# A change to a kernel

A Trainium2 kernel in raw Bass. Each change is traced through the code before it is run; then its result is given, and at the end why.

## The inputs

From the reference program:

~~~python
kernel_name = 'mk_vit_tower_d1_tok_img256_r4_f95d22'
~~~

The reference program's inputs, by name, type and shape:

~~~text
x: float32 [4, 64, 64, 64]
L0_tok_qkv_w: float32 [192, 64]
L0_tok_qkv_b: float32 [192]
L0_tok_proj_w: float32 [64, 64]
L0_tok_proj_b: float32 [64]
L0_attn_in_W: float32 [128, 64]
L0_attn_in_b: float32 [128]
L0_attn_A_W: float32 [2, 128, 128]
L0_attn_B_W: float32 [2, 128, 128]
L0_attn_B_b: float32 [2, 128]
L0_attn_C_W: float32 [2, 128, 128]
L0_attn_C_b: float32 [2, 128]
L0_attn_D_W: float32 [2, 128, 128]
L0_attn_D_b: float32 [2, 128]
L0_attn_ln_w: float32 [2, 128]
L0_attn_ln_b: float32 [2, 128]
L0_attn_out_W: float32 [64, 128]
L0_attn_out_b: float32 [64]
L0_ffn_route_id: int32 [64]
L0_ffn_Wi: float32 [128, 64]
L0_ffn_bi: float32 [128]
L0_ffn_Wr: float32 [2, 16, 128, 128]
L0_ffn_br: float32 [2, 16, 128]
L0_ffn_Ws: float32 [2, 1, 128, 128]
L0_ffn_bs: float32 [2, 1, 128]
L0_ffn_Wo: float32 [64, 128]
L0_ffn_bo: float32 [64]
~~~

## The kernel

This version passes the check below. Parts that the changes do not touch are left out, as marked.

~~~python
import numpy as np
import concourse.bass as bass
from concourse import mybir
from contextlib import ExitStack
class Names:
    pass
BATCH, ROWS, COLS, FEAT = 4, 64, 64, 64
HALF = 2
BROWS = (BATCH // HALF) * ROWS
WIN = 8
NPOS = WIN * WIN
HEADS, HD = 8, 8
PAIRS = (BROWS // WIN) * (COLS // WIN)
TILES = BROWS // WIN
PPT = PAIRS // TILES
HID = 128
LAYERS = 2
EXPERTS = 16
# ... lines 19 to 21 left out
SEGS = 64
SEG = BATCH * ROWS * COLS // SEGS
# ... lines 24 to 28 left out
C_MASK = C_STACK + NPOS
C_COSQ = C_MASK + HEADS
C_SINQ, C_COSK, C_SINK = C_COSQ + 64, C_COSQ + 128, C_COSQ + 192
C_END = C_COSQ + 256
def shape_constants():
# ... lines 34 to 46 left out
    pos = np.arange(NPOS)
# ... lines 48 to 54 left out
    c[:, C_COSK:C_COSK + 64] = cos
    c[:, C_SINK:C_SINK + 64] = sin
    return c
(W_Q, W_K, W_V, W_PROJ, W_FIN0, W_FIN1, W_OUT0, W_OUT1, W_FOUT, W_IN, W_A0, W_A1, W_B0, W_B1, W_C0, W_C1,
 W_D0, W_D1, W_S0, W_S1) = range(20)
NW = 20
(V_BQ, V_BK, V_BV, V_PROJ, V_IN, V_BB0, V_BB1, V_CB0, V_CB1, V_DB0, V_DB1, V_LW0, V_LW1, V_LB0, V_LB1,
 V_OUT, V_FI, V_BO, V_BS0, V_BS1, V_BR) = range(21)
NV = V_BR + LAYERS * EXPERTS
(D_PROJ, D_C0, D_C1, D_B1, D_OUT) = range(5)
def at_least(eng, sem, count):
    if isinstance(count, int) and count <= 0:
        return
    eng.wait_ge(sem, count)
# ... lines 69 to 76 left out
def within(t, count):
    return not isinstance(t, int) or 0 <= t < count
def stand_apart(eng, sem):
    eng.sem_inc(sem, 1)
def program(nc, a, out):
    F32, I32 = mybir.dt.float32, mybir.dt.int32
    ctx = ExitStack()
    with ctx:
        def sb(name, shape, dt=F32):
            return ctx.enter_context(nc.sbuf_tensor(name, shape, dt))
        def sem(name):
            return ctx.enter_context(nc.semaphore(name))
        m = Names()
        m.nc, m.a, m.out, m.sem, m.F32, m.I32 = nc, a, out, sem, F32, I32
# ... lines 91 to 93 left out
        m.wt = sb("wt", [128, NW, 128])
        m.experts = sb("experts", [128, LAYERS, EXPERTS + 1, HID + 1])
        m.route = sb("route", [1, SEGS], I32)
        m.entry = sb("entry", [128, BATCH, ROWS + 1])
        m.vec = sb("vec", [128, 64])
# ... lines 99 to 107 left out
        m.ring = sb("ring", [128, 2, NT])
        m.warm = m.ring[:, 0, :].rearrange("p (k n) -> p k n", n=CHUNKS)
        m.gap = m.ring[:, 1, 0:CHUNKS]
# ... lines 111 to 117 left out
        for layer in range(LAYERS):
            recurrence(m, layer)
            mix_and_norm(m, layer)
# ... lines 121 to 124 left out
def prepare(m, B):
    a, sem, ALU = m.a, m.sem, m.ALU
    m.rows = m.ring[0:64, 0, 0:128]
    ident = m.const[:, C_IDENT:C_IDENT + 128]
    zeroed, const_in, attn_in, vec_in = (sem(n) for n in ("zeroed", "const_in", "attn_in", "vec_in"))
    turned, taken, small, small_out = (sem(n) for n in ("turned", "taken", "small", "small_out"))
    m.x_ready = [sem(f"at_x_ready{n}") for n in range(2)]
    with m.nc.Block() as block:
        @block.sync
        def _(sp):
# ... lines 135 to 137 left out
            for p in range(HALF):
                half = slice(64 * p, 64 * p + 64)
                sp.dma_start(m.wt[half, W_Q:W_V + 1, half], a["L0_tok_qkv_w"].rearrange("(n r) c -> r n c", n=3))\
                    .then_inc(attn_in, 16)
                sp.dma_start(m.wt[half, W_PROJ, half], a["L0_tok_proj_w"]).then_inc(attn_in, 16)
# ... lines 143 to 153 left out
        def _(pe):
            pe.wait_ge(const_in, 16)
            pe.wait_ge(attn_in, 16 * 2 * HALF)
            for n, w in enumerate((W_Q, W_K, W_V, W_PROJ)):
                last = pe.transpose(m.bank[0][:, 128 * n:128 * n + 128], m.wt[:, w, :], ident)
            last.then_inc(turned, 1)
            pe.wait_ge(vec_in, 16 * 2 * HALF)
            pe.matmul(m.bank[2][:, 0:64], m.rows, ident[0:64, 0:64], start=True, stop=True).then_inc(small, 1)
            pe.wait_ge(taken, 1)
            pe.wait_ge(small_out, 1)
            product_sums(m, pe, m.bank[3], (D_PROJ,)).then_inc(small, 1)
        @block.vector
        def _(dve):
            dve.memset(m.wt[:, 0:W_IN, :], 0.0).then_inc(zeroed, 1)
            dve.memset(m.rows, 0.0).then_inc(zeroed, 1)
            dve.memset(m.entry[:, :, 0:1], 0.0)
            dve.memset(B.q_bd[:, :, :, :], 0.0)
            dve.memset(B.o_bd[:, :, :], 0.0)
            dve.memset(B.v_aug[:, :, :, :, :], 0.0).then_inc(zeroed, 1)
            dve.wait_ge(zeroed, 3)
            v_heads = B.v_aug.rearrange("p a b (c k) d -> p (a b) c k d", k=2)
            for k in range(2):
                dve.memset(v_heads[64 * k:64 * k + 64, :, :, k, HD], 1.0)
            dve.wait_ge(const_in, 16)
            for n, c in enumerate((C_MEAN64, C_MEAN128)):
                dve.tensor_copy(m.mean_r[:, n, :], m.const[:, c:c + 128])
            dve.wait_ge(turned, 1)
            dve.tensor_copy(m.wt[:, W_Q:W_PROJ + 1, :].rearrange("p n c -> p (n c)"), m.bank[0][:, :]).then_inc(taken, 1)
            dve.wait_ge(small, 1)
            dve.tensor_copy(m.vec[:, :], m.bank[2][:, 0:64]).then_inc(small_out, 1)
            dve.wait_ge(small, 2)
            dve.tensor_copy(m.dvec[:, D_PROJ:D_PROJ + 1], m.bank[3][:, D_PROJ:D_PROJ + 1])
def load_x(m, B, sp, t, par):
    for p in range(HALF):
        src = m.a["x"][2 * p:2 * p + 2].rearrange("b r c f -> (b r c) f")[bass.ds(t * NT, NT), :]
        sp.dma_start(B.x_tok[:, par, :, p, :], src.rearrange("(n q) f -> q n f", q=128)).then_inc(m.x_ready[par], 16)
def load_rest(m, sp):
    a = m.a
    m.rest_in, m.n_rest = m.sem("rest_in"), 0
    m.route_raw = m.ring[0:1, 1, 0:SEGS].bitcast(m.I32)
    def load(dst, src):
        sp.dma_start(dst, src).then_inc(m.rest_in, 16)
        m.n_rest += 16
    for p in range(HALF):
        half = slice(64 * p, 64 * p + 64)
        load(m.rows[V_OUT:V_OUT + 1, half], row_of(a["L0_attn_out_b"]))
        load(m.rows[V_BO:V_BO + 1, half], row_of(a["L0_ffn_bo"]))
        load(m.wt[:, W_IN, half], a["L0_attn_in_W"])
        load(m.wt[:, W_FIN0 + p, half], a["L0_ffn_Wi"])
        load(m.wt[half, W_OUT0 + p, :], a["L0_attn_out_W"])
    load(m.wt[0:FEAT, W_FOUT, :], a["L0_ffn_Wo"])
    for slot, name in ((W_A0, "A_W"), (W_B0, "B_W"), (W_C0, "C_W"), (W_D0, "D_W")):
        load(m.wt[:, slot:slot + LAYERS, :], a["L0_attn_" + name].rearrange("l h d -> h l d"))
    load(m.wt[:, W_S0:W_S0 + LAYERS, :], a["L0_ffn_Ws"].rearrange("l s h d -> h (l s) d"))
    for row, name in ((V_IN, "L0_attn_in_b"), (V_FI, "L0_ffn_bi")):
        load(m.rows[row:row + 1, :], row_of(a[name]))
    for row, name in ((V_BB0, "B_b"), (V_CB0, "C_b"), (V_DB0, "D_b"), (V_LW0, "ln_w"), (V_LB0, "ln_b")):
        load(m.rows[row:row + LAYERS, :], a["L0_attn_" + name])
    load(m.rows[V_BS0:V_BS0 + LAYERS, :], a["L0_ffn_bs"].rearrange("l s h -> (l s) h"))
    load(m.rows[V_BR:V_BR + LAYERS * EXPERTS, :], a["L0_ffn_br"].rearrange("l e h -> (l e) h"))
    load(m.route_raw, row_of(a["L0_ffn_route_id"]))
# ... lines 215 to 222 stand in the diff
    NGW = len(jobs) // 4
    with m.nc.Block() as block:
        @block.tensor
        def _(pe):
            pe.wait_ge(m.rest_in, m.n_rest)
            pe.matmul(m.bank[NGW][:, 0:64], m.rows, ident[0:64, 0:64], start=True, stop=True).then_inc(small, 1)
            for g in range(NGW):
                for n, (w, mv, plus) in enumerate(jobs[4 * g:4 * g + 4]):
                    dst = m.bank[g][:, 128 * n:128 * n + 128]
                    if mv is ident and not plus:
                        last = pe.transpose(dst, w, ident)
                        continue
                    last = pe.matmul(dst, w, mv, start=True, stop=not plus)
                    if plus:
                        last = pe.matmul(dst, ident, mv, start=False, stop=True)
                last.then_inc(turned, 1)
            pe.wait_ge(small_out, 1)
            pe.wait_ge(weights, NGW)
            product_sums(m, pe, m.bank[NGW + 1], (D_C0, D_C1, D_B1, D_OUT)).then_inc(small, 1)
        @block.scalar
        def _(act):
            for g in range(NGW):
                act.wait_ge(turned, g + 1)
                at = W_FIN0 + 4 * g
                act.activation(m.wt[:, at:at + 4, :].rearrange("p n c -> p (n c)"), m.bank[g][:, :], ACT.Copy)\
                    .then_inc(weights, 1)
        @block.vector
# ... lines 250 to 282 stand in the diff
    w = lambda n: m.wt[:, n, :]
    sums = {D_PROJ: [(ident, v(V_PROJ)), (w(W_PROJ), v(V_BV))],
            D_C0: [(cent, v(V_CB0)), (cent, v(V_DB0))],
            D_C1: [(cent, v(V_CB1)), (cent, v(V_DB1)), (w(W_D1), v(V_LB0))],
            D_B1: [(ident, v(V_BB1)), (w(W_B1), v(V_LB0))],
            D_OUT: [(ident, v(V_OUT)), (w(W_OUT0), v(V_LB1)), (w(W_OUT1), v(V_LB1))]}
    for d in which:
        for k, (x, y) in enumerate(sums[d]):
            last = pe.matmul(bank[:, d:d + 1], x, y, start=(k == 0), stop=(k == len(sums[d]) - 1))
    return last
def attention_buffers(m):
    B = Names()
    B.x_tok = m.big1[:, 0:2 * NT].rearrange("p (s n h f) -> p s n h f", s=2, h=HALF, f=FEAT)
    cur = [0]
    def buf(*shape):
        n = int(np.prod(shape))
        v = m.big2[:, cur[0]:cur[0] + n]
        cur[0] += n
        assert cur[0] <= CHUNKS * COLS
        if len(shape) == 1:
            return v
        names = "abcde"[:len(shape)]
        return v.rearrange("p (" + " ".join(names) + ") -> p " + " ".join(names),
                           **{c: s for c, s in zip(names, shape)})
    B.x_now = buf(2, PPT, 2, NPOS)
    B.rot = buf(4, NT)
    B.q_bd = buf(2, PPT, 128)
    B.k_rot = buf(2, PPT, NPOS)
    B.k_mask = buf(4, HEADS, NPOS)
    B.shifted = buf(2, HEADS, NPOS)
    B.probs = buf(2, NT)
    B.probs_t = buf(2, 4, 128)
    B.v_aug = buf(2, PPT * HALF, HEADS, HD + 1)
    B.top = buf(2, HEADS)
    B.inv = buf(4, HEADS)
    B.o_bd = buf(PPT, 128)
    B.o_t = buf(NT)
    return B
def window_attention(m, B):
    nc, sem, ALU, ACT, AX = m.nc, m.sem, m.ALU, m.ACT, m.AX
    x_now, rot, q_bd, k_rot, k_mask, shifted = B.x_now, B.rot, B.q_bd, B.k_rot, B.k_mask, B.shifted
    probs, probs_t, v_aug, top, inv, o_bd, o_t = B.probs, B.probs_t, B.v_aug, B.top, B.inv, B.o_bd, B.o_t
    b_s, b_pt, b_o, b_h = m.bank[0:2], m.bank[2:4], m.bank[4:6], m.bank[7]
    first_banks = (m.bank[6], b_s[0], b_o[1], b_h)
    bo_psum = [b[:, :].rearrange("p (n s) -> p n s", s=256) for b in b_o]
    cst = lambda c, n: m.const[:, c:c + n]
    table = lambda c: cst(c, NPOS).unsqueeze(1).broadcast_to([128, PPT, NPOS])
    x_ready = m.x_ready
    experts_in = [sem(f"experts_in{l}") for l in range(LAYERS)]
    S = Names()
    S.turned, S.added = sem("at_experts_turned"), sem("at_experts_added")
    S.x_turned, S.x_placed, S.x_placed_too = (sem("at_" + n) for n in ("x_turned", "x_placed", "x_placed_too"))
    b_e = (*b_s, m.bank[6])
    fours = [(l, e) for l in range(LAYERS) for e in range(0, EXPERTS, 4)]
    S.x_mm, S.copied, S.v_copied = (sem("at_" + n) for n in ("x_mm", "copied", "v_copied"))
    S.swapped, S.sin_done, S.cos_done = (sem("at_" + n) for n in ("swapped", "sin_done", "cos_done"))
    S.q_ready, S.krot, S.kmask, S.scores, S.maxed = (sem("at_" + n) for n in ("q_ready", "krot", "kmask", "scores", "maxed"))
    S.shifted, S.probs, S.pt, S.pt_copied, S.av = (sem("at_" + n) for n in ("shifted", "probs", "pt", "pt_copied", "av"))
    S.inv, S.normed, S.ot, S.ot_copied, S.proj = (sem("at_" + n) for n in ("inv", "normed", "ot", "ot_copied", "proj"))
    S.h, = (sem("at_" + n) for n in ("h",))
    def over_tiles(eng, tile):
        tile(0, 0, "first")
        tile(1, 1, "mid")
        tile(2, 0, "mid")
        with eng.Fori(1, (TILES - 2) // 2) as u:
            tile(u * 2 + 1, 1, "mid")
            tile(u * 2 + 2, 0, "mid")
        tile(TILES - 1, (TILES - 1) % 2, "last")
        tile(TILES, TILES % 2, "drain")
    def flags(kind):
        return kind != "drain", kind in ("first", "mid"), kind != "first"
    with nc.Block() as block:
        @block.tensor
        def _(pe):
            def turn_x(t, par):
                at_least(pe, x_ready[par], (t - par) * 16 + 32)
                if isinstance(t, int) and t == 1:
                    pe.wait_ge(S.v_copied, 4)
                at_least(pe, S.h, t - 2)
                for n in range(4):
                    last = pe.transpose(b_h[:, 128 * n:128 * n + 128],
                                        B.x_tok[:, par, n, :, :].rearrange("p h f -> p (h f)"), cst(C_IDENT, 128))
                last.then_inc(S.x_turned, 1)
            def product(t, par, n):
                first = isinstance(t, int) and t == 0
                b_x = first_banks[n] if first else m.bank[6]
                if n == 0:
                    at_least(pe, S.x_placed, t + 1)
                if n == 2:
                    at_least(pe, S.x_placed_too, t + 1)
                if not first:
                    if n == 0:
                        at_least(pe, S.v_copied, t * 4)
                    elif n < 3:
                        at_least(pe, S.copied, t * 2 + n)
                    else:
                        at_least(pe, S.v_copied, t * 4 + 2)
                if n < 2:
                    pe.matmul(b_x[:, :], m.wt[:, (W_Q, W_K)[n], :], x_now[:, par, :, 0, :],
                              start=True, stop=True).then_inc(S.x_mm, 1)
                else:
                    for k in range(4):
                        pr = 4 * (n - 2) + k
                        tok = x_now[:, par, pr, :, :].rearrange("p a n -> p (a n)")
                        last = pe.matmul(b_x[:, 128 * k:128 * k + 128], tok, m.wt[:, W_V, :], start=True, stop=True)
                    last.then_inc(S.x_mm, 1)
# ... lines 389 to 393 left out
            def turn_experts(groups):
                for g in groups:
# ... lines 396 to 401 left out
                    for n in range(4):
                        last = pe.transpose(b_e[g % 3][:, 128 * n:128 * n + 128], m.experts[:, l, e + n, 0:HID],
                                            cst(C_IDENT, 128))
                    last.then_inc(S.turned, 1)
            def tile(t, par, kind):
                now, nxt, prev = flags(kind)
                for j in range(PPT):
# ... lines 409 to 416 left out
                    if prev and j == 4:
                        at_least(pe, S.normed, t * 8)
                        at_least(pe, S.h, t - 1)
                        for pr in range(PPT):
                            last = pe.matmul(b_h[:, NPOS * pr:NPOS * (pr + 1)], o_bd[:, pr, :], cst(C_STACK, NPOS),
# ... lines 422 to 444 left out
                    if prev and j == 6:
                        at_least(pe, S.ot_copied, t)
                        pe.matmul(b_h[:, :], m.wt[:, W_PROJ, :], o_t, start=True, stop=True).then_inc(S.proj, 1)
# ... lines 448 to 458 left out
        def _(dve):
# ... lines 460 to 463 left out
            def sin_term(t, n):
                dve.wait_ge(S.copied, t * 2 + n + 1)
                stand_apart(dve, m.apart)
                dve.stream_shuffle(rot[:, 2 * n + 1, :], rot[:, 2 * n, :], [f ^ 1 for f in range(32)])\
                    .then_inc(S.swapped, 1)
                dve.wait_ge(S.swapped, t * 2 + n + 1)
                term = rot[:, 2 * n + 1, :].rearrange("p (w n) -> p w n", n=NPOS)
                dve.tensor_tensor(term, term, table((C_SINQ, C_SINK)[n]), ALU.mult).then_inc(S.sin_done, 1)
            def tile(t, par, kind):
                now, nxt, prev = flags(kind)
                for j in range(PPT):
                    i = t * PPT + j
                    if now:
                        at_least(dve, S.scores, i + 1)
                        at_least(dve, S.shifted, i - 1)
                        sc = b_s[j % 2][:, :].rearrange("p (h n) -> p h n", n=NPOS)
                        dve.tensor_reduce(top[:, j % 2, :], sc, AX.X, ALU.max).then_inc(S.maxed, 1)
                        dve.wait_ge(S.maxed, i + 1)
                        at_least(dve, S.probs, i - 1)
                        dve.tensor_tensor(shifted[:, j % 2], sc, top[:, j % 2, :].unsqueeze(2)
                                          .broadcast_to([128, HEADS, NPOS]), ALU.subtract).then_inc(S.shifted, 1)
                    if (now and j in (4, 6)) or (prev and j in (0, 2)):
                        jj = (j - 4) % PPT
                        b = (jj // 2) % 2
                        n0 = t * 8 + (j - 4)
                        at_least(dve, S.av, i - 2)
                        if jj == 0:
                            at_least(dve, S.ot, t)
                        halves = [(slice(64 * p, 64 * p + 64), slice(72 * p, 72 * p + 72)) for p in range(HALF)]
                        outs = [bo_psum[b][s, :, c].rearrange("p n (h d) -> p n h d", d=HD + 1) for s, c in halves]
                        for p, (s, c) in enumerate(halves):
                            dve.reciprocal(inv[s, 2 * b:2 * b + 2, :], outs[p][:, :, :, HD]).then_inc(S.inv, 1)
                        for p, (s, c) in enumerate(halves):
                            dve.wait_ge(S.inv, n0 + 1 + p)
                            dve.tensor_tensor(
                                o_bd[s, jj:jj + 2, 64 * p:64 * p + 64].rearrange("p n (h d) -> p n h d", d=HD),
                                outs[p][:, :, :, 0:HD],
                                inv[s, 2 * b:2 * b + 2, :].unsqueeze(3).broadcast_to([64, 2, HEADS, HD]),
                                ALU.mult).then_inc(S.normed, 1)
                    if nxt and j == 0:
                        place_x(t + 1, 1 - par)
                    if nxt and j in (2, 3):
                        sin_term(t + 1, j - 2)
                    if kind == "drain" and j == 3:
                        for g, (l, e) in enumerate(fours):
                            dve.wait_ge(S.turned, g + 1)
                            dve.tensor_copy(m.experts[:, l, e:e + 4, 0:HID],
                                            b_e[g % 3][:, :].rearrange("p (n c) -> p n c", c=128)).then_inc(S.added, 1)
            place_x(0, 0)
            for n in range(2):
                sin_term(0, n)
            over_tiles(dve, tile)
        @block.scalar
        def _(act):
            def place_x(t, par):
                act.wait_ge(S.x_placed, t + 1)
                act.activation(x_now[:, par, :, 1, :], x_now[:, par, :, 0, :], ACT.Copy).then_inc(S.x_placed_too, 1)
            def qk_copy(t, n):
                b_x = first_banks[n] if isinstance(t, int) and t == 0 else m.bank[6]
                at_least(act, S.x_mm, t * 4 + 1 + n)
                at_least(act, S.krot if n else S.q_ready, t if n else t * 2)
                act.activation(rot[:, 2 * n, :], b_x[:, :], ACT.Identity, bias=m.vec[:, V_BQ + n:V_BQ + n + 1])\
                    .then_inc(S.copied, 1)
            def v_copy(t, par, n):
                at_least(act, S.x_mm, t * 4 + 3 + n)
                b_x = first_banks[2 + n] if isinstance(t, int) and t == 0 else m.bank[6]
                at_least(act, S.av, t * PPT - PPT)
                src = b_x[:, :].rearrange("p (a c k d) -> p a c k d", a=8, c=4, k=2)
                dst = v_aug[:, par, 8 * n:8 * n + 8, :, :].rearrange("p a (c k) d -> p a c k d", k=2)
                for k in range(2):
                    s = slice(64 * k, 64 * k + 64)
                    act.activation(dst[s, :, :, k, 0:HD], src[s, :, :, k, :], ACT.Copy).then_inc(S.v_copied, 1)
            def tile(t, par, kind):
                now, nxt, prev = flags(kind)
                for j in range(PPT):
                    i = t * PPT + j
                    if now:
                        at_least(act, S.shifted, i + 1)
                        at_least(act, S.pt, i - 1)
                        act.activation(probs[:, j % 2, :], shifted[:, j % 2].rearrange("p h n -> p (h n)"),
                                       ACT.Exp).then_inc(S.probs, 1)
                    if (now and j >= 1) or (prev and j < 1):
                        at_least(act, S.pt, i)
                        at_least(act, S.av, i - 2)
                        act.activation(probs_t[:, (j + 1) % 2].rearrange("p c n -> p (c n)"),
                                       b_pt[(j + 1) % 2][:, :], ACT.Copy).then_inc(S.pt_copied, 1)
                    if nxt and j == 0:
                        place_x(t + 1, 1 - par)
                    if nxt and j in (1, 2):
                        qk_copy(t + 1, j - 1)
                    if nxt and j in (4, 5):
                        v_copy(t + 1, 1 - par, j - 4)
                    if prev and j == 5:
                        at_least(act, S.ot, t)
                        at_least(act, S.proj, t - 1)
                        act.activation(o_t, b_h[:, :], ACT.Copy).then_inc(S.ot_copied, 1)
                    if prev and j == 7:
                        at_least(act, S.proj, t)
                        act.activation(m.h[:, bass.ds(t * WIN - WIN, WIN), :].rearrange("p i (w j) -> p w i j", j=WIN),
                                       b_h[:, :].rearrange("p (w i j) -> p w i j", w=WIN, j=WIN),
                                       ACT.Identity, bias=m.dvec[:, D_PROJ:D_PROJ + 1]).then_inc(S.h, 1)
            place_x(0, 0)
            for n in range(2):
                qk_copy(0, n)
            for n in range(2):
                v_copy(0, 0, n)
            over_tiles(act, tile)
        @block.gpsimd
        def _(pool):
            def mask(i, par, jj):
                at_least(pool, S.scores, i - 3)
                pool.tensor_tensor(k_mask[:, jj % 4], k_rot[:, par, jj, :].unsqueeze(1).broadcast_to([128, HEADS, NPOS]),
                                   cst(C_MASK, HEADS).unsqueeze(2).broadcast_to([128, HEADS, NPOS]),
                                   ALU.mult).then_inc(S.kmask, 1)
            def cos_term(t, n):
                pool.wait_ge(S.swapped, t * 2 + n + 1)
                term = rot[:, 2 * n, :].rearrange("p (w n) -> p w n", n=NPOS)
                pool.tensor_tensor(term, term, table((C_COSQ, C_COSK)[n]), ALU.mult).then_inc(S.cos_done, 1)
            def add_q(t, par):
                pool.wait_ge(S.cos_done, t * 2 + 1)
                pool.wait_ge(S.sin_done, t * 2 + 1)
                at_least(pool, S.scores, t * PPT - PPT)
                at_least(pool, S.kmask, t * PPT - 2)
                for p in range(HALF):
                    s = slice(64 * p, 64 * p + 64)
                    at_least(pool, S.q_ready, t * 2 + p)
                    pool.tensor_tensor(q_bd[s, par, :, 64 * p:64 * p + 64],
                                       rot[s, 0, :].rearrange("p (w n) -> p w n", n=NPOS),
                                       rot[s, 1, :].rearrange("p (w n) -> p w n", n=NPOS), ALU.add).then_inc(S.q_ready, 1)
                at_least(pool, S.q_ready, t * 2 + 2)
            def add_k(t, par):
                pool.wait_ge(S.cos_done, t * 2 + 2)
                pool.wait_ge(S.sin_done, t * 2 + 2)
                at_least(pool, S.kmask, t * PPT - PPT)
                pool.tensor_tensor(k_rot[:, par].rearrange("p w n -> p (w n)"), rot[:, 2, :], rot[:, 3, :],
                                   ALU.add).then_inc(S.krot, 1)
                pool.wait_ge(S.krot, t + 1)
            def tile(t, par, kind):
                now, nxt, prev = flags(kind)
                for j in range(PPT):
                    i = t * PPT + j
                    if nxt and j == 3:
                        cos_term(t + 1, 0)
                        add_q(t + 1, 1 - par)
                    if nxt and j == PPT - 3:
                        cos_term(t + 1, 1)
                        add_k(t + 1, 1 - par)
                    if now and j < PPT - 3:
                        mask(i + 3, par, j + 3)
                    elif nxt:
                        mask(i + 3, 1 - par, j + 3 - PPT)
            cos_term(0, 0)
            add_q(0, 0)
            cos_term(0, 1)
            add_k(0, 0)
            for jj in range(3):
                mask(jj, 0, jj)
            over_tiles(pool, tile)
        @block.sync
        def _(sp):
            load_rest(m, sp)
            for l in range(LAYERS):
                sp.dma_start(m.experts[:, l, 0:EXPERTS, 0:HID], m.a["L0_ffn_Wr"][l].rearrange("e h d -> h e d"))\
                    .then_inc(experts_in[l], 16)
            with sp.Fori(1, TILES // 2) as k:
                for par in range(2):
                    t = k * 2 + par
                    sp.wait_ge(S.x_turned, t - 1)
                    stand_apart(sp, m.apart)
                    load_x(m, B, sp, t, par)
def mean_product(m, pe, bank, which, slot):
    for n in range(2):
        last = pe.matmul(bank, m.mean_r[:, which, :], m.halves[:, n, slot, :], start=(n == 0), stop=(n == 1))
    return last
def norm_and_project(m, kind):
    sem, ALU, ACT = m.sem, m.ALU, m.ACT
    m.x1 = m.big1[:, :].rearrange("p (c n) -> p c n", n=CHUNKS)
    m.y = m.big2[:, CHUNKS * COLS - BROWS * COLS:]
    h = m.h[:, :, :].rearrange("p r c -> p (r c)")
    buf = m.big2[:, 0:6 * NT].rearrange("p (n c) -> p n c", c=NT)
    square, rstd, u = buf[:, 0:2], buf[:, 2:4], buf[:, 4:6]
    N = Names()
    N.centred, N.squared, N.variance, N.log, N.rstd = (sem(f"{kind}_" + n) for n in ("centred", "squared", "variance", "log", "rstd"))
    N.scaled, N.product, N.copied0, N.copied1 = (sem(f"{kind}_" + n) for n in ("scaled", "product", "copied0", "copied1"))
    N.summed, N.added, N.rounded, N.rest = (sem(f"{kind}_" + n) for n in ("summed", "added", "rounded", "rest"))
    b_c, b_v, b_x = m.bank[0:4], m.bank[4:6], m.bank[6:8]
    w = lambda c: m.const[:, c:c + 128]
    project, add = kind == "in", kind == "ffn"
    def over_tiles(eng, slot):
        over_slots(eng, TILES, slot, 3 if add else 2, 1 if project else 0)
    with m.nc.Block() as block:
        @block.tensor
        def _(pe):
            def out_product(t, q):
                at_least(pe, N.added, t - 1)
                for p in range(HALF):
                    last = pe.matmul(b_x[q % 2][:, :], m.wt[:, W_OUT0 + p, :],
                                     m.x1[:, :, bass.ds(t * WIN + p * BROWS, WIN)],
                                     start=(p == 0), stop=(p == HALF - 1))
                last.then_inc(N.summed, 1)
            def centre(t, q):
                if add:
                    at_least(pe, N.added, t + 1)
                at_least(pe, N.scaled, t - 3)
                pe.matmul(b_c[q][:, :], w(C_CENT64), h[:, bass.ds(t * NT, NT)], start=True, stop=True)\
# ... lines 669 to 673 left out
            def in_product(t, q):
# ... lines 675 to 677 left out
                for p in range(HALF):
                    half = slice(64 * p, 64 * p + 64)
                    pe.matmul(b_x[p][:, :], m.wt[half, W_IN, :], u[half, q % 2, :], start=True, stop=True)\
                        .then_inc(N.product, 1)
            def slot(s, q):
                if within(s, TILES):
                    variance(s, q)
                if add and within(s + 3, TILES):
# ... lines 686 to 695 left out
        def _(act):
            def slot(s, q):
# ... lines 698 to 707 left out
                if project and within(s - 1, TILES):
                    at_least(act, N.product, s * 2 - 1)
                    dst, src = copy_in(s - 1, 0)
                    act.activation(dst, src, ACT.Identity, bias=m.vec[:, V_IN:V_IN + 1]).then_inc(N.copied0, 1)
# ... lines 712 to 714 left out
        def _(dve):
            def slot(s, q):
                if within(s + 1, TILES):
                    at_least(dve, N.squared, s + 2)
                    at_least(dve, N.variance, s)
                    q1 = (q + 1) % 2
                    dve.tensor_copy(m.halves[:, 0, q1, :], square[:, q1, :]).then_inc(N.rounded, 1)
                    at_least(dve, N.rounded, s + 2)
                    dve.tensor_tensor(m.halves[:, 1, q1, :], square[:, q1, :], m.halves[:, 0, q1, :].bitcast(m.F32),
                                      ALU.subtract).then_inc(N.rest, 1)
                if within(s, TILES):
                    at_least(dve, N.rstd, s + 1)
                    if project:
                        at_least(dve, N.product, s * 2 - 2)
                    dst = u[:, q % 2, :] if project else m.y[:, bass.ds(s * NT, NT)]
                    dve.tensor_tensor(dst, b_c[q][:, :], rstd[:, q % 2, :], ALU.mult).then_inc(N.scaled, 1)
                if add and within(s + 3, TILES):
                    at_least(dve, N.summed, s + 4)
                    tile = m.h[:, bass.ds((s + 3) * WIN, WIN), :].rearrange("p i c -> p c i")
                    dve.scalar_tensor_tensor(tile, b_x[(q + 1) % 2][:, :].rearrange("p (c i) -> p c i", i=WIN),
                                             m.dvec[:, D_OUT:D_OUT + 1], tile, ALU.add, ALU.add).then_inc(N.added, 1)
                if project and within(s - 1, TILES):
                    at_least(dve, N.product, s * 2)
                    dst, src = copy_in(s - 1, 1)
                    dve.tensor_scalar(dst, src, m.vec[:, V_IN:V_IN + 1], None, ALU.add).then_inc(N.copied1, 1)
            over_tiles(dve, slot)
def recurrence(m, layer):
    sem, ALU, ACT = m.sem, m.ALU, m.ACT
    x1 = m.x1
    hs = m.hs = m.big2[:, :].rearrange("p (c n) -> p c n", n=CHUNKS)
    GROUPS, GB = 2, BATCH // 2
    GC = CHUNKS // GROUPS
    w_a, w_b = m.wt[:, W_A0 + layer, :], m.wt[:, W_B0 + layer, :]
    bias = m.vec[:, V_BB0:V_BB0 + 1] if layer == 0 else m.dvec[:, D_B1:D_B1 + 1]
    cols = [slice(GC * g, GC * g + GC) for g in range(GROUPS)]
    bank = [[m.bank[2 * g + k][:, 0:GC] for k in range(2)] for g in range(GROUPS)]
    T = f"l{layer}_"
    summed = [sem(T + f"summed{g}") for g in range(GROUPS)]
    stepped = [sem(T + f"stepped{g}") for g in range(GROUPS)]
    again_summed = [sem(T + f"again_summed{g}") for g in range(GROUPS)]
    again_stepped = [sem(T + f"again_stepped{g}") for g in range(GROUPS)]
    again_first, cleared, compared, counted = (sem(T + n) for n in ("again_first", "cleared", "compared", "counted"))
    warm = [m.warm[:, k, :] for k in range(2)]
    entry = [m.entry[:, GB * g:GB * g + GB, 0:ROWS] for g in range(GROUPS)]
    ending = [m.entry[:, GB * g:GB * g + GB, 1:ROWS + 1] for g in range(GROUPS)]
    by_row = lambda v: v.rearrange("p (b r) -> p b r", r=ROWS)
    MAIN = COLS + 1
    with m.nc.Block() as block:
# ... lines 763 to 768 stand in the diff
                                  ALU.subtract).then_inc(compared, 1)
            dve.wait_ge(compared, GROUPS)
            dve.tensor_tensor(m.gap, m.gap, m.gap, ALU.mult).then_inc(compared, 1)
            dve.wait_ge(compared, GROUPS + 1)
            dve.tensor_scalar(m.gap, m.gap, TOL * TOL, None, ALU.is_le).then_inc(compared, 1)
            dve.wait_ge(compared, GROUPS + 2)
            dve.tensor_reduce(m.agree[:, :], m.gap.rearrange("p (b r) -> p b r", r=ROWS)[:, :, 0:ROWS - 1],
                              m.AX.XY, ALU.min).then_inc(compared, 1)
            dve.wait_ge(counted, 1)
            dve.tensor_copy(m.flag[:, :], m.bank[7][0:1, 0:1])
        def step_a(pe, g, k, state, done, ready, count):
            pe.wait_ge(ready[g], count)
            pe.matmul(bank[g][k % 2], w_a, state, start=False, stop=True).then_inc(done[g], 1)
        def step_b(pe, g, par, c):
            x = x1[:, c, cols[g]] if isinstance(c, int) else \
                x1[:, bass.ds(c, 1), cols[g]].rearrange("p a n -> p (a n)")
            pe.matmul(bank[g][par], w_b, x, start=True, stop=False)
        def state_at(c, g):
            return hs[:, c, cols[g]] if isinstance(c, int) else \
                hs[:, bass.ds(c, 1), cols[g]].rearrange("p a n -> p (a n)")
        def main_pass(pe, done, ready, base, last_b=True):
            for g in range(GROUPS):
                step_a(pe, g, 0, entry[g], done, ready, base + 1)
                step_b(pe, g, 1, 1)
            with pe.Fori(0, (COLS - 2) // 2) as u:
                for k in (1, 2):
                    for g in range(GROUPS):
                        step_a(pe, g, k, state_at(u * 2 + (k - 1), g), done, ready, u * 2 + (base + 1 + k))
                        step_b(pe, g, (k + 1) % 2, u * 2 + (k + 1))
            for g in range(GROUPS):
                step_a(pe, g, COLS - 1, state_at(COLS - 2, g), done, ready, base + COLS)
        def main_states(act, done, ready, base):
            def step(k, par):
                for g in range(GROUPS):
                    act.wait_ge(done[g], base + 1 + k if isinstance(k, int) else k + (base + 1))
                    act.activation(state_at(k, g), bank[g][par], ACT.Tanh, bias=bias).then_inc(ready[g], 1)
            with act.Fori(0, COLS // 2) as u:
                step(u * 2, 0)
                step(u * 2 + 1, 1)
        @block.tensor
        def _(pe):
            C0 = COLS - WARM
            pe.wait_ge(cleared, 1)
            for g in range(GROUPS):
                step_b(pe, g, 0, C0)
            for g in range(GROUPS):
# ... lines 815 to 861 left out
def mix_and_norm(m, layer):
    sem, ALU, ACT = m.sem, m.ALU, m.ACT
# ... lines 864 to 866 left out
    w_c, w_d = m.wt[:, W_C0 + layer, :], m.wt[:, W_D0 + layer, :]
    bias = m.dvec[:, D_C0 + layer:D_C0 + layer + 1]
    M = Names()
    M.mixed, M.squared, M.variance, M.log = (sem(f"mix{layer}_" + n) for n in ("mixed", "squared", "variance", "log"))
    M.rstd, M.written, M.rounded, M.rest = (sem(f"mix{layer}_" + n) for n in ("rstd", "written", "rounded", "rest"))
    square = m.ring
    rstd = (m.wt[:, W_Q:W_PROJ + 1, :].rearrange("p n c -> p (n c)"), m.const[:, C_MEAN64:C_MEAN64 + NT])
    def over_tiles(eng, slot):
        over_slots(eng, STEPS, slot, 2, 0)
    with m.nc.Block() as block:
# ... lines 877 to 905 left out
        def _(dve):
            def slot(s, q):
# ... lines 908 to 915 left out
                if within(s, STEPS):
                    at_least(dve, M.rstd, s + 1)
                    dve.scalar_tensor_tensor(x[:, bass.ds(s * NT, NT)], b_y[q][:, :], bias, rstd[q % 2],
                                             ALU.add, ALU.mult).then_inc(M.written, 1)
            over_tiles(dve, slot)
def routed_ffn(m):
    sem, ALU, ACT = m.sem, m.ALU, m.ACT
# ... lines 923 to 933 left out
    expert = buf(LAYERS, RING, 2, HID + 1)
# ... lines 935 to 942 left out
    R.final, R.turned, R.result = (sem("ffn_" + n) for n in ("final", "turned", "result"))
# ... lines 944 to 953 left out
    def runs(u, stage):
        return not isinstance(u, int) or 0 <= u - stage < UNITS
    with m.nc.Block() as block:
        @block.tensor
        def _(pe):
            def unit(t, q):
                par = q % 2
                u = t * 2 + par
                if runs(u, 0):
                    at_least(pe, R.relu1, u - 1)
                    pe.matmul(b1[par][:, :], m.wt[:, W_FIN0 + par, :], m.y[:, bass.ds(t * NT, NT)],
                              start=True, stop=True).then_inc(R.mm1, 1)
                for st, src, dst, ready, free, done in (
                        (1, act1[:, 1 - par], b2, R.relu1, R.relu2, R.mm2),
                        (2, act2[:, par], b3, R.relu2, R.relu3, R.mm3)):
                    if runs(u, st):
# ... lines 970 to 973 left out
                        for s in range(2):
                            c = slice(SEG * s, SEG * s + SEG)
                            last = pe.matmul(dst[(q - st) % 2][:, c], expert[:, st - 1, (q - st) % RING, s, 0:HID],
                                             src[:, c], start=True, stop=True)
                        last.then_inc(done, 1)
                if runs(u, 3):
# ... lines 980 to 983 left out
                    pe.matmul(b_final[64 * p:64 * p + 64, :], m.wt[:, W_FOUT, 0:FEAT], act3[:, (q - 3) % RING],
                              start=True, stop=True).then_inc(R.mm4, 1)
                if par == 1 and runs(u, 5):
# ... lines 987 to 991 left out
                    last.then_inc(R.turned, 1)
            over_units(pe, unit)
        @block.scalar
        def _(act):
            def unit(t, q):
                par = q % 2
                u = t * 2 + par
                if runs(u, 0):
                    at_least(act, R.mm1, u + 1)
                    at_least(act, R.mm2, u - 1)
                    act.activation(act1[:, par, :], b1[par][:, :], ACT.Relu, bias=m.vec[:, V_FI:V_FI + 1]).then_inc(R.relu1, 1)
                if runs(u, 1):
                    at_least(act, R.mm2, u)
                    at_least(act, R.mm3, u - 2)
                    for s in range(2):
                        c = slice(SEG * s, SEG * s + SEG)
                        last = act.activation(act2[:, 1 - par, c], b2[1 - par][:, c], ACT.Relu,
                                              bias=expert[:, 0, (q - 1) % RING, s, HID:HID + 1])
# ... lines 1010 to 1012 left out
        def _(dve):
            def unit(t, q):
                par = q % 2
                u = t * 2 + par
                if runs(u, 2):
# ... lines 1018 to 1020 left out
                    for s in range(2):
                        c = slice(SEG * s, SEG * s + SEG)
                        last = dve.tensor_scalar(act3[:, (q - 2) % RING, c], b3[par][:, c],
                                                 expert[:, 1, (q - 2) % RING, s, HID:HID + 1], 0.0, ALU.add, ALU.max)
                    last.then_inc(R.relu3, 1)
                if par == 0 and runs(u, 4):
                    at_least(dve, R.mm4, u - 2)
                    at_least(dve, R.turned, t - 2)
                    dve.scalar_tensor_tensor(final, b_final[:, :], m.vec[:, V_BO:V_BO + 1],
                                             h[:, bass.ds((t - 2) * NT, NT)], ALU.add, ALU.add).then_inc(R.final, 1)
                if par == 1 and runs(u, 5):
                    slot = q // 2
                    at_least(dve, R.turned, t - 1)
# ... lines 1034 to 1038 left out
        def _(pool):
            def unit(t, q):
                par = q % 2
                u = t * 2 + par
                if runs(u, 0):
                    at_least(pool, R.relu3, u - RING + 1)
                    if not isinstance(u, int):
                        stand_apart(pool, m.apart)
                    for s in range(2):
                        e = pool.value_load(m.route[0:1, bass.ds(t * 2 + (par * SEGS // 2 + s), 1)],
                                            min_val=0, max_val=EXPERTS)
                        pool.tensor_copy(expert[:, :, q, s, :],
                                         m.experts[:, :, bass.ds(e, 1), :].rearrange("p l a c -> p l (a c)"))\
# ... lines 1052 to 1086 left out
~~~

## The check

Each version is built for the chip and then run in the instruction-level simulator with its race detector on. The run must end, and the outputs must be finite and agree with the reference within bounds. A version can fail by a data race, a semaphore race, a deadlock, NaN or inf, wrong values, a read of memory that it has not written, or a refusal by the build. The simulator fills memory that was never written with NaN and refuses most reads of bytes that still belong to an earlier tile.

## Change 1, to the kernel above

~~~diff
--- before.py
+++ after.py
@@ -215,8 +215,7 @@
 def fold_weights(m):
     sem, ALU, ACT = m.sem, m.ALU, m.ACT
     ident, cent = (m.const[:, c:c + 128] for c in (C_IDENT, C_CENT128))
-    turned, weights, small, small_out, route = (sem("rest_" + n) for n in ("turned", "weights", "small", "small_out", "route"))
-    route_f, valid, valid2 = (m.ring[0:1, 1, SEGS * n:SEGS * (n + 1)] for n in (1, 2, 3))
+    turned, weights, small, small_out = (sem("rest_" + n) for n in ("turned", "weights", "small", "small_out"))
     jobs = [(m.wt[:, n, :], ident, False) for n in range(W_FIN0, W_C0)]
     jobs += [(m.wt[:, n, :], cent, n >= W_D0) for n in range(W_C0, W_S0)]
     jobs += [(m.wt[:, n, :], ident, True) for n in (W_S0, W_S1)]
@@ -250,33 +249,34 @@
         def _(dve):
             dve.wait_ge(small, 1)
             dve.tensor_copy(m.vec[:, :], m.bank[NGW][:, 0:64]).then_inc(small_out, 1)
-            dve.wait_ge(m.rest_in, m.n_rest)
-            dve.tensor_copy(route_f, m.route_raw).then_inc(route, 1)
-            dve.wait_ge(route, 1)
-            dve.tensor_scalar(valid, route_f, 0.0, None, ALU.is_ge).then_inc(route, 1)
-            dve.tensor_scalar(valid2, route_f, float(EXPERTS), None, ALU.is_lt).then_inc(route, 1)
-            dve.wait_ge(route, 3)
-            dve.tensor_tensor(valid, valid, valid2, ALU.mult).then_inc(route, 1)
-            dve.wait_ge(route, 4)
-            dve.scalar_tensor_tensor(route_f, route_f, -float(EXPERTS), valid, ALU.add, ALU.mult).then_inc(route, 1)
-            dve.wait_ge(route, 5)
-            dve.tensor_scalar(m.route[:, :], route_f, float(EXPERTS), None, ALU.add)
-            dve.wait_ge(small_out, 1)
-            dve.wait_ge(weights, NGW)
-            for l in range(LAYERS):
-                shared = m.vec[:, V_BS0 + l:V_BS0 + l + 1]
-                dve.tensor_scalar(m.experts[:, l, 0:EXPERTS, HID:HID + 1],
-                                  m.vec[:, V_BR + l * EXPERTS:V_BR + (l + 1) * EXPERTS].unsqueeze(2),
-                                  shared, None, ALU.add)
-                dve.tensor_copy(m.experts[:, l, EXPERTS, HID:HID + 1], shared)
-                dve.tensor_copy(m.experts[:, l, EXPERTS, 0:HID], m.wt[:, W_S0 + l, :])
-                of_layer = m.experts[:, l, 0:EXPERTS, 0:HID]
-                dve.tensor_tensor(of_layer, of_layer, m.wt[:, W_S0 + l, :].unsqueeze(1)
-                                  .broadcast_to([128, EXPERTS, 128]), ALU.add)
             dve.wait_ge(small, 2)
             dve.tensor_copy(m.dvec[:, D_C0:D_OUT + 1], m.bank[NGW + 1][:, D_C0:D_OUT + 1])
             for slot, scale in ((W_B1, V_LW0), (W_D1, V_LW0), (W_OUT0, V_LW1), (W_OUT1, V_LW1)):
                 dve.tensor_scalar(m.wt[:, slot, :], m.wt[:, slot, :], m.vec[:, scale:scale + 1], None, ALU.mult)
+def prepare_experts(m, dve):
+    ALU = m.ALU
+    route = m.sem("route")
+    route_f, valid, valid2 = (m.ring[0:1, 1, SEGS * n:SEGS * (n + 1)] for n in (1, 2, 3))
+    dve.tensor_copy(route_f, m.route_raw).then_inc(route, 1)
+    dve.wait_ge(route, 1)
+    dve.tensor_scalar(valid, route_f, 0.0, None, ALU.is_ge).then_inc(route, 1)
+    dve.tensor_scalar(valid2, route_f, float(EXPERTS), None, ALU.is_lt).then_inc(route, 1)
+    dve.wait_ge(route, 3)
+    dve.tensor_tensor(valid, valid, valid2, ALU.mult).then_inc(route, 1)
+    dve.wait_ge(route, 4)
+    dve.scalar_tensor_tensor(route_f, route_f, -float(EXPERTS), valid, ALU.add, ALU.mult).then_inc(route, 1)
+    dve.wait_ge(route, 5)
+    dve.tensor_scalar(m.route[:, :], route_f, float(EXPERTS), None, ALU.add)
+    for l in range(LAYERS):
+        shared = m.vec[:, V_BS0 + l:V_BS0 + l + 1]
+        dve.tensor_scalar(m.experts[:, l, 0:EXPERTS, HID:HID + 1],
+                          m.vec[:, V_BR + l * EXPERTS:V_BR + (l + 1) * EXPERTS].unsqueeze(2),
+                          shared, None, ALU.add)
+        dve.tensor_copy(m.experts[:, l, EXPERTS, HID:HID + 1], shared)
+        dve.tensor_copy(m.experts[:, l, EXPERTS, 0:HID], m.wt[:, W_S0 + l, :])
+        of_layer = m.experts[:, l, 0:EXPERTS, 0:HID]
+        dve.tensor_tensor(of_layer, of_layer, m.wt[:, W_S0 + l, :].unsqueeze(1)
+                          .broadcast_to([128, EXPERTS, 128]), ALU.add)
 def product_sums(m, pe, bank, which):
     ident, cent = (m.const[:, c:c + 128] for c in (C_IDENT, C_CENT128))
     v = lambda n: m.vec[:, n:n + 1]
@@ -763,6 +763,8 @@
         @block.vector
         def _(dve):
             dve.memset(warm[1], 0.0).then_inc(cleared, 1)
+            if layer == 0:
+                prepare_experts(m, dve)
             for g in range(GROUPS):
                 dve.wait_ge(stepped[g], WARM + MAIN)
                 dve.tensor_tensor(by_row(m.gap[:, cols[g]]), by_row(hs[:, COLS - 1, cols[g]]), ending[g],
~~~

### Trace

1. Hunks, in order.
 - `fold_weights` header: semaphore `rest_route` and views `route_f`, `valid`, `valid2` go; `turned`, `weights`, `small`, `small_out` stay.
 - `fold_weights` vector body: the route arithmetic, the experts' bias and shared-weight additions, and four kinds of wait go (`rest_in`, `route`, `small_out`, `weights`). The dvec copy and the scaling of W_B1, W_D1, W_OUT0 and W_OUT1 stay.
 - New `prepare_experts(m, dve)`: the same instructions, with a semaphore named `route`, on ring slot 1, `m.route`, `m.experts`, `m.vec` and `m.wt[:, W_S0 + l]`.
 - `recurrence` vector body: for layer 0 the helper runs after the memset of `warm[1]` and before the wait on `stepped`.

2. Do the removed waits leave a hazard in `fold_weights`? The vector queue now holds `wait_ge(small, 1)`, the copy to `m.vec` with `small_out` +1, `wait_ge(small, 2)`, the dvec copy, then four scalings.
 The scalings read `m.vec[:, scale]`, written by the same engine. The Trainium skill's Vector page says that the drain does not make a same-engine read-after-write safe, so program order alone would not do. The tensor engine executes `pe.wait_ge(small_out, 1)` and `pe.wait_ge(weights, NGW)` before `product_sums(...).then_inc(small, 1)`. So `small` = 2 implies `small_out` = 1 (the copy completed). The hazard is ordered through the tensor engine.

3. Do the scalings see the folded weights? ScalarE writes `m.wt[:, at:at + 4, :]` with `weights` +1 per group; jobs cover W_FIN0 to W_S1, slots 4 to 19, sixteen jobs, so NGW = 4. `weights` >= 4 precedes the second `small` increment, hence precedes the scalings. In the other direction, `product_sums` reads W_B1, W_D1, W_OUT0 and W_OUT1 before they are scaled. Its last matmul carries the increment, and the PSUM page states that matmuls complete in program order. Both directions hold.
 The removed `rest_in` wait guarded `route_raw` on the vector queue. The tensor engine still waits for `m.rest_in` before its first matmul, so the block does not end before those loads.

4. When does the helper run relative to those loads and folds? It sits in a later `nc.Block`. The `recurrence` step operands are products of earlier stages, and earlier blocks here hand over buffers to the next without semaphores (for instance `m.vec` from `prepare` to `window_attention`). On the vector queue itself, `wait_ge(small, 2)` in `fold_weights` already implies `rest_in` = `n_rest`, `small_out` = 1 and `weights` = 4. The helper's inputs `route_raw`, `m.vec`, W_S0 and W_S1 are therefore complete through a wait on the same queue. The call order itself stands in left-out lines 111 to 117; the loop over layers is printed after them.

5. Does the raw route survive until then? NT is 8 × 64 = 512, and `route_raw` is `ring[0:1, 1, 0:64]`. The helper's views are columns 64–127, 128–191 and 192–255 of slot 1. The new gap in time contains `norm_and_project(m, "in")`, whose printed writes go to `big2`, `m.halves`, `m.x1` and PSUM. `m.halves` has two halves of two slots of 512 columns, twice the size of the ring, so it cannot be a view of it. The printed user of the whole ring, `square = m.ring`, is `mix_and_norm`, which runs after `recurrence` for the layer. No printed line overwrites the route.

6. Does the recurrence itself use those bytes at the same time? `m.warm` is slot 0, two pieces of 256; `warm[1]` is columns 256–511 of slot 0. ScalarE and TensorE warm states are in slot 0, disjoint from slot 1. `m.gap` is `ring[:, 1, 0:256]`, and overlaps all four route views on partition 0. Its writer is `dve.tensor_tensor(by_row(m.gap[:, cols[g]]), ...)`, later on the same queue after `wait_ge(stepped[g], WARM + MAIN)`. The write of `valid2` finished before `route` >= 3, and `route_f`'s last write before `route` >= 5. The last read of `route_f` is the write to `m.route`, with four further instructions per layer, eight in all, between it and the gap write. The gap result is computed from `hs` and `ending`, not from old gap contents, so the route's remains do not leak in.

7. Are the dependent instructions inside the helper fenced? First copy gives `route` = 1, both comparisons give 3, the product 4, the combined operation 5; the waits are 1, 3, 4, 5, the last two each with a single possible set of increments. For `wait_ge(route, 3)`, three increments in total exist at that point. The semaphore is touched by one engine only. Per layer, column HID and columns 0:HID are disjoint, and slot EXPERTS is disjoint from slots 0:EXPERTS; `of_layer` in place has identical access patterns. No read follows a write there.

8. Are `m.experts` and W_S still right? Transposed experts are written by the vector engine in the attention drain, with `S.added`, long before. W_S0 and W_S1 are slots 18 and 19; the scaled slots and `rstd`'s W_Q to W_PROJ leave them alone. `m.vec` has no printed later writer. So the values equal those of the earlier placement. Readers of `m.route` and `m.experts` after the helper appear only in `routed_ffn`, after both layers; layer 1 does not repeat the addition because of `if layer == 0`.

9. Could the long vector work block the recurrence? `cleared` is incremented by the memset before the helper, and TensorE waits only `cleared` 1 before its steps. `stepped` counts accumulate without the vector engine, so `wait_ge(stepped[g], WARM + MAIN)` is met late but is met. Any repeat pass in lines 815 to 861 is left out; `counted` waits for the comparison anyway. No cycle arises.

10. Is the name legal? The semaphore `route` shares its name with the SBUF tensor `sb("route", ...)`; before, it was `rest_route`. The Trainium skill does not say whether names of the two kinds collide. Creating a semaphore inside an open block has a counterpart in `load_rest`'s `m.sem("rest_in")`, and the total count is unchanged. `m.route_raw` is set as an attribute in `load_rest`, traced earlier. Operands are the same SBUF views on the same engine; no PSUM is touched.

11. The riskiest access is the gap write over the route scratch and the late read of `route_raw`. The first is closed by its place on the vector queue after the `route` waits and the `stepped` wait; the second by slot 1 having no printed writer in between. The removed waits are covered by `wait_ge(small, 2)`. What remains is the shared name and left-out lines, both small. The forecast is a pass.

Verdict before the run: it passes the check (chance of passing: 90 in 100).

### Result

The version failed with a data race.

~~~text
RaceCondition: Single-core race (core 0)
WRITE(ring) without proper synchronization with prior op READ(ring) which is DVE instruction #690, but this WRITE is only synchronized with DVE instructions through #689.
Prior Instruction I-3312 : DVE TensorScalarPtr wait:S[route]>=5 out=[dt.int32@route_set:[[64, 1], [1, 64]]] in=[dt.float32@ring_set+576:[[1024, 1], [1, 64]], 16] op0=AluOpType.add reverse0=False op1=AluOpType.bypass reverse1=False apply_transpose=False is_tensor_scalar_addr=False is_scalar_tensor_tensor=False is_tensor_tensor_scan=False negate_second_output=False 
Current Instruction I-3322 : DVE TensorTensor wait:S[l0_stepped0]>=89 out=[dt.float32@ring_set+512:[[1024, 128], [1, 128]]] in=[dt.float32@big2_set+16128:[[16384, 128], [1, 128]], dt.float32@entry_set+1:[[260, 128], [65, 2], [1, 64]]] op=AluOpType.subtract  update:S[l0_compared]++1
~~~

## Trying a fix

The message names I-3312, the `tensor_scalar` that reads `route_f` (`ring_set+576`, 64 columns) into `m.route`, as DVE instruction #690. I-3322 is the first gap subtraction. It writes `ring_set+512`, 128 columns, after `l0_stepped0` >= 89, and is synchronized only through #689. The ranges share columns 576 to 639 on partition 0. `route` >= 5 precedes the read and proves nothing of its completion; the read carries no increment, `stepped` counts ScalarE work, and queue order is not completion. Calling `prepare_experts` inside `recurrence` put both accesses in one block. A repair needs an increment on that read and a wait before the gap write. The helper's end serves, leaving layer 1 untouched. The earlier reads of `route_raw`, `valid` and `valid2` are covered by `route` >= 1, 4 and 5.

~~~diff
--- before.py
+++ after.py
@@ -267,5 +267,5 @@
     dve.scalar_tensor_tensor(route_f, route_f, -float(EXPERTS), valid, ALU.add, ALU.mult).then_inc(route, 1)
     dve.wait_ge(route, 5)
-    dve.tensor_scalar(m.route[:, :], route_f, float(EXPERTS), None, ALU.add)
+    dve.tensor_scalar(m.route[:, :], route_f, float(EXPERTS), None, ALU.add).then_inc(route, 1)
     for l in range(LAYERS):
         shared = m.vec[:, V_BS0 + l:V_BS0 + l + 1]
@@ -278,4 +278,5 @@
         dve.tensor_tensor(of_layer, of_layer, m.wt[:, W_S0 + l, :].unsqueeze(1)
                           .broadcast_to([128, EXPERTS, 128]), ALU.add)
+    dve.wait_ge(route, 6)
 def product_sums(m, pe, bank, which):
     ident, cent = (m.const[:, c:c + 128] for c in (C_IDENT, C_CENT128))
~~~

The sixth increment fires when the read of `route_f` completes, and `wait_ge(route, 6)` stands before both gap writes, so the reported pair is ordered. The count is exact: one, two, one, one and one increments make six, all on the vector queue ahead of the wait, so no deadlock follows. The helper's remaining accesses touch no ring bytes. The remaining risk is a second conflict in left-out lines that this race hid, which seems small. Chance of passing: 93 in 100.

The patched version passed the check.

The run confirms that the sixth increment and `wait_ge(route, 6)` clear the race, with no second fault behind it; the patched version was not run on a chip. The patch cures the fault and gives up none of the move. The wait could also stand directly after the write to `m.route`. "A repair needs an increment on that read" was too strict: an increment on a later vector instruction, waited for before the gap write, would also serve. The forecast's "both gap writes" are the two subtractions; two in-place writes of `m.gap` follow them.

## Why change 1 failed

The message points to the rule: the checker wants a wait that covers the read, or an explicit drain, between a DVE instruction's read and a later DVE instruction's overwrite, even though both are on one engine. Before the change, DVE waits on its own later increments, such as `at_least(dve, N.rounded, s + 2)`, preceded any gap write.

On a chip, harm is not expected. The PSUM page gives strict FIFO, and on the Vector page one intervening DVE op removed the measured stale reads; here eight compute instructions and the `stepped` wait intervene. That measurement is of read-after-write, and this pair was not run on a chip.

The trace in hindsight. Step 6 went wrong. It found the exact pair, then closed it as "later on the same queue after `wait_ge(stepped[g], WARM + MAIN)`", with "eight in all, between it and the gap write". Queue position and a count of instructions were taken for an order, though step 2 had cited the warning that same-engine program order alone does not make a read-after-write safe. It was not asked which increment follows the last read.

The printed code answers this: none of the eight instructions carries a `.then_inc` either, and, as step 9 says, TensorE waits only for `cleared` before its steps, so `stepped` does not descend from the read.

Step 7 checked the fences up to `route` 5 and omitted the read after it. Step 11 repeated step 6's closure as "its place on the vector queue after the `route` waits".

To carry over. When a block using scratch is moved next to another writer of the same bytes, find for the last read of the scratch an increment on it or on a later compute instruction of its engine that the writer's wait depends on, or an explicit drain. For this checker, same-engine order with instructions in between does not replace it.
